# A change to a kernel

A Trainium2 kernel in raw Bass. Each change is traced through the code before it is run; then its result is given, and at the end why.

## The inputs

The reference program's inputs, by name, type and shape:

~~~text
L0_attn_x: float32 [16, 512, 128]
L0_attn_Wq: float32 [128, 128]
L0_attn_bq: float32 [128]
L0_attn_Wk: float32 [128, 128]
L0_attn_bk: float32 [128]
L0_attn_Wv: float32 [128, 128]
L0_attn_bv: float32 [128]
L0_attn_Wo: float32 [128, 128]
L0_attn_bo: float32 [128]
L0_ffn_gate_w: float32 [8, 128]
L0_ffn_w1: float32 [8, 512, 128]
L0_ffn_w2: float32 [8, 128, 512]
L0_ffn_w3: float32 [8, 512, 128]
~~~

## The kernel

This version passes the check below. Parts that the changes do not touch are left out, as marked.

~~~python
from contextlib import ExitStack
import numpy as np
import concourse.bass as bass
from concourse import mybir
P = 128
NB, L, D = 16, 512, 128
NH = 16
DK = D // NH
NT = NB * L
QC = L // P
HG = 4
NG = NH // HG
VW = 32
# ... lines 14 to 26 left out
FIRST = 2 * ROUTED * L // TK - (E - 1)
# ... lines 28 to 34 left out
BIG = 3.0e38
def layer(nc, xT, x, wqT, wkT, wvT, woT, bq, bk, bv, bo, gateT, w1T, w3T, w2T, out):
    f32, bf16, i32 = mybir.dt.float32, mybir.dt.bfloat16, mybir.dt.int32
    ALU, ACT, AXX = mybir.AluOpType, mybir.ActivationFunctionType, mybir.AxisListType.X
    q_parts_d = nc.dram_tensor("q_parts_d", [2, PARTS, DK, NH * L], bf16).ap()
    k_parts_d = nc.dram_tensor("k_parts_d", [2, KPLANES, DK, NH * L], bf16).ap()
# ... lines 41 to 46 left out
    with ctx:
# ... lines 48 to 55 left out
        pt_flat = [sb(f"probs{n}", [P, HG * QC * L]) for n in range(2)]
        PT = [t[:, :].rearrange("p (j c q) -> p j c q", j=HG, c=QC) for t in pt_flat]
        xT_sb = [sb(f"xT{n}", [D, L]) for n in range(2)]
        x_sb = sb("x", [P, QC, D])
        wq_sb, wk_sb, wo_sb = (sb(n, [D, D]) for n in ("wq", "wk", "wo"))
# ... lines 61 to 71 left out
        maxima_sb = [sb(f"{n}_maxima", [P, MB, L], bf16) for n in "qk"]
        QM, KM = ([t[:, n, :] for n in range(MB)] for t in maxima_sb)
        full = [sb(f"full_{n}", [P, L]) for n in "qk"]
        qk_parts = [sb(f"{n}_parts", [P, PARTS, L], bf16) for n in "qk"]
        VE = [sb(f"values{n}", [P, QC, NH, VW]) for n in range(2)]
# ... lines 77 to 81 left out
        TN = sb("TN", [P, NG, L // VW, VW])
        recips = sb("recips", [P, 3, NG * QC * HG])
        T1, T2 = (sb(n, [P, NG, L // VW, DK]) for n in ("T1", "T2"))
        attn = sb("attn", [P, L // VW, NG, DK])
        attnT = sb("attnT", [D, L])
# ... lines 87 to 91 left out
        LL = sb("logits", [P, 2, QC, E])
# ... lines 93 to 97 left out
        H = sb("H", [P, 2, QC, E])
# ... lines 99 to 110 left out
        XE = [sb(f"sent{n}", [P, QC, 2, ROW]) for n in range(2)]
# ... lines 112 to 125 left out
        def psum(name, banks):
            return ctx.enter_context(nc.psum_tensor(name, [P, banks, L], f32))
# ... lines 128 to 132 left out
        RING, YRING = 6, 3
# ... lines 134 to 137 left out
        XGT = [parts_flat[1][:, n * TK:(n + 1) * TK] for n in range(2)]
# ... lines 139 to 144 left out
        HH = [carve(0, at + n * FC * TK, FC * TK).rearrange("p (c q) -> p c q", c=FC) for n in range(2)]
        at += 2 * FC * TK
        YO = [carve(0, at + n * TK, TK).rearrange("p (w d) -> p w d", w=HALVES) for n in range(YRING)]
        W1T, W3T = ([t[:, :] for t in ts] for ts in (xT_sb, full))
        up_ps, lin_ps = (mx_ps[:, 2 * n:2 * n + 2, :].rearrange("p k (c q) -> p (k c) q", q=TK) for n in range(2))
        y_ps = ring_ps[1][:, 0, :]
        def tile_by_expert(first, last):
            words = (last - first) * E
            return [parts_flat[0][0:1, n * words:(n + 1) * words].rearrange("p (t e) -> p t e", e=E) for n in range(2)]
        FRING, RRING, FSTATS = 8, 7, 4
        def carve3(n):
            return carve(1, n * L, L).rearrange("p (c d) -> p c d", c=QC)
        Y0, Y1 = ([carve3(FRING * k + n) for n in range(FRING)] for k in range(2))
        RES = [regions[3][:, n * L:(n + 1) * L].rearrange("p (c d) -> p c d", c=QC) for n in range(RRING)]
        def statistics(at, words):
            first = RRING * L + FSTATS * QC * at
# ... lines 161 to 166 left out
        SUMS_HELD = len(sum_ps)
# ... lines 168 to 175 left out
        s_split, s_split_step = sem("qk_split"), sem("qk_split_step")
        s_first_split, s_first_stored = sem("first_split"), [sem(f"first_{n}_stored") for n in "qk"]
        s_cleared = sem("values_and_rows_cleared")
        s_parts_stored, STORES = [sem(f"{n}_parts_stored") for n in "qk"], (16, 16 * 3)
        s_qk_loaded, UNIT_LOADS = [sem(f"qk_loaded{n}") for n in range(2 * NG)], 16 * 2
        s_maxima_in, MAXIMA_LOADS = [sem(f"maxima_operands_loaded{n}") for n in range(MB)], 16 * 2 * 2
        s_v_step = sem("values_without_key0")
        s_mx_ready, s_mx_done = sem("mx_ready"), sem("mx_done")
        s_m_split, s_m_split_step = sem("m_split"), sem("m_split_step")
        s_m_loaded = [sem(f"m_loaded{n}") for n in range(2)]
        s_ring_ready, s_ring_done = sem("ring_ready"), sem("ring_done")
        s_pv_ready, s_acc_drained = sem("pv_ready"), sem("acc_drained")
        s_norm, s_at = sem("norm_step"), sem("attn_transposed")
        s_xb, s_ysum = sem("x_plus_bo"), sem("residual_sum")
        s_ln, s_rstd = sem("ln_step"), sem("rstd_done")
        s_rt, s_expd, s_offs = sem("route_step"), sem("expd_done"), sem("offsets_step")
        s_sent_step, s_scattered = sem("sent_x"), sem("scattered")
        s_tab, s_tab_done = sem("table_step"), sem("table_done")
        s_ends, s_pad = sem("expert_ends"), sem("padding_stored")
        s_w13, s_w2 = sem("expert_weights_in"), sem("expert_weights_out")
        s_xg = [sem(f"xg_loaded{n}") for n in range(RING)]
        s_xb_in = [sem(f"row_blocks_loaded{n}") for n in range(BRING)]
        s_turned = sem("rows_turned")
        s_up, s_lin, s_silu, s_h = sem("up_ready"), sem("lin_ready"), sem("silu_done"), sem("h_done")
        s_w_copied = sem("tile_weights_copied")
        s_y_ready, s_y = sem("y_ready"), sem("y_drained")
        s_y_out = [sem(f"y_scattered{n}") for n in range(YRING)]
        s_f_in = [sem(f"final_loaded{n}") for n in range(FRING)]
        s_f_step, s_f_rstd, s_f_sum = sem("final_step"), sem("final_rstd"), sem("final_sum")
        s_f_norm = sem("final_norm")
        s_f_stored = [sem(f"final_stored{n}") for n in range(RRING)]
        s_f_vareps = sem("final_vareps")
        UNITS, STEPS = NB * NG, 2 * QC
        PERIODS = range(-2, NB * NG)
        def is_unit(u):
# ... lines 211 to 221 stand in the diff
        for what in BEFORE:
            ring_at[what] = ring_count
            ring_count += 1
        for p in PERIODS:
            for k in range(STEPS):
                if is_unit(p):
                    ring_at["st", p, 2 * k] = ring_count
                    ring_at["st", p, 2 * k + 1] = ring_count + 1
                    ring_count += 2
                if k == 1 and is_unit(p + 1):
                    ring_at["mT", p + 1] = ring_count
                    ring_count += 1
                if (p, k) in ONCE:
                    ring_at[ONCE[p, k]] = ring_count
                    ring_count += 1
                if p > -2 and (p % NG, k) in BEHIND:
                    name, off = BEHIND[p % NG, k]
                    if is_seq(p // NG + off):
                        ring_at[name, p // NG + off] = ring_count
                        ring_count += 1
        TAIL_RING = {(1, 1): ("px", NB - 2), (5, 0): ("wo0", NB - 1), (5, 1): ("wo1", NB - 1),
                     (15, 1): ("px", NB - 1)}
        TAIL = ring_count
# ... lines 245 to 252 stand in the diff
            return s_qk_loaded[u % (2 * NG)], UNIT_LOADS * (u // (2 * NG) + 1)
        def maxima_in(u):
            return s_maxima_in[u % MB], MAXIMA_LOADS * (u // MB + 1)
        def stored(b, which):
            return s_parts_stored[which], STORES[which] * (b + 1)
        def first_stored(which):
            return s_first_stored[which], 16 * (which + 1)
        def score_rows(t, g):
            return t[0:KR, HG * g:HG * (g + 1), :]
        def score_queries(b, g):
            return q_parts_d[b % 2, :, :, HG * g * L:HG * (g + 1) * L].rearrange("t d q -> (t d) q")\
                .unsqueeze(1).to_broadcast([PARTS * DK, PARTS, HG * L])
        def score_keys(b, g):
            first = k_parts_d[b % 2, 1:1 + PARTS, :, HG * g * L:HG * (g + 1) * L]
            return bass.AP(first.tensor, first.offset, [[NH * L, PARTS * DK], [DK * NH * L, PARTS], [1, HG * L]])
        def maxima_rows(t, u, r):
            return t[u % MB][r:P:2, :]
        def maxima_queries(u):
            b, g = divmod(u, NG)
            first = q_parts_d[b % 2, 0:2, :, HG * g * L:HG * (g + 1) * L]
            return bass.AP(first.tensor, first.offset, [[L, HG], [NH * L, 2 * DK], [1, L]])
        def maxima_keys(u, r):
            b, g = divmod(u, NG)
            first = k_parts_d[b % 2, r:r + 2, :, HG * g * L:HG * (g + 1) * L]
            return bass.AP(first.tensor, first.offset, [[L, HG], [NH * L, 2 * DK], [1, L]])
        def split_no(b, which):
            return 2 * (b - 1) + which
        def split_done(b, which):
            return (s_first_split, 8 - which) if b == 0 else (s_split, split_no(b, which) + 1)
        def halves(t):
            return HALVES if t < FULL else 1
        def rows_in(t):
            return s_xg[t % RING], 16 * (t // RING + 1)
        def blocks_in(t):
            return s_xb_in[t % BRING], 16 * (P // VW) * (t // BRING + 1)
# ... lines 288 to 297 left out
        def _(sp):
            def load_xT(b):
                if is_seq(b - 2):
                    sp.wait_ge(s_ring_ready, ring_at["v1", b - 2] + 1)
                sp.dma_start(xT_sb[b % 2][:, :], xT[:, b * L:(b + 1) * L]).then_inc(s_xT[b % 2], 16)
            load_xT(0)
            sp.dma_start(wk_sb[:, :], wkT).then_inc(s_weights_qk, 16)
# ... lines 305 to 312 left out
            def by_head(planes):
                return planes.rearrange("t d (h q) -> (d h) t q", q=L)
            def load_x(b):
                if is_seq(b - 1):
                    sp.wait_ge(s_ysum, b)
                sp.dma_start(x_sb[:, :, :], x_b[b]).then_inc(s_x, 16)
            def store_parts(b, which):
                sp.wait_ge(*split_done(b, which))
                if is_seq(b - 2):
# ... lines 322 to 341 left out
            def load_qk(u):
# ... lines 343 to 346 left out
                if is_unit(u - 2 * NG):
                    sp.wait_ge(s_ring_ready, ring_at["st", u - 2 * NG, 15] + 1)
# ... lines 349 to 360 left out
            def load_weights(u, s_loaded, *weights):
                sp.wait_ge(s_ring_ready, ring_at["st", u, 15] + 1)
                words = slice(E * F // NG * (u % NG), E * F // NG * (u % NG + 1))
# ... lines 364 to 387 left out
            for p in PERIODS[1:]:
# ... lines 389 to 391 left out
                if g == 1 and is_seq(b - 1):
                    load_x(b - 1)
                if g == 1 and is_seq(b + 2):
# ... lines 395 to 468 left out
        def _(pe):
            def ring_bank(*what):
                n = ring_at[what]
                if n >= 3:
                    pe.wait_ge(s_ring_done, n - 2 if n < TAIL else n)
                return bank_of(n)
            def maxima(u, c):
                n = QC * u + c
                if n >= 1:
                    pe.wait_ge(s_mx_done, n)
                if c == 0:
                    pe.wait_ge(*maxima_in(u))
                q, k = QM[u % MB], KM[u % MB]
                for j in range(HG):
                    rows = slice(VW * j, VW * (j + 1))
                    last = nc.tensor.matmul(mx_ps[:, j, :], q[rows, P * c:P * (c + 1)], k[rows, :], start=True, stop=True)
                last.then_inc(s_mx_ready, 1)
            def scores(u, i):
                b, g = divmod(u, NG)
                h, c = HG * g + i // QC, i % QC
                bank = ring_bank("st", u, i)
                if i == 0:
                    pe.wait_ge(*qk_loaded(u))
                    pe.wait_ge(s_m_loaded[u % 2], 16 * MR * (u // 2 + 1))
                nc.tensor.matmul(bank, KS[b % 2][0:KR + MR, h, P * c:P * (c + 1)],
                                 QS[b % 2][0:KR + MR, h, :], start=True, stop=True).then_inc(s_ring_ready, 1)
            def values(u, c):
                b, g = divmod(u, NG)
                if c == 0:
                    if u > 0:
                        pe.wait_ge(s_acc_drained, u)
                    pe.wait_ge(s_v_step, 3 * (b + 1))
                pe.wait_ge(s_ring_done, ring_at["st", u, (HG - 1) * QC + c] + 1)
                for j in range(HG):
                    last = nc.tensor.matmul(acc_ps[VW * j:VW * (j + 1), 0, :], VE[b % 2][:, c, HG * g + j, :],
                                            PT[u % 2][:, j, c, :], start=(c == 0), stop=(c == QC - 1))
                if c == QC - 1:
                    last.then_inc(s_pv_ready, 1)
            def negmax_to_rows(u):
                bank = ring_bank("mT", u)
                pe.wait_ge(s_mx_done, QC * (u + 1))
                nc.tensor.transpose(bank[0:HG * QC, 0:P], rowmax[u % 2][:, :], ident[:, :])\
# ... lines 511 to 523 stand in the diff
                    pe.wait_ge(s_woh, 1)
                    nc.tensor.matmul(bank[:, 0:E], centre[:, :], gate_sb[:, :], start=True, stop=True)
                    nc.tensor.transpose(bank[:, P:2 * P], wog_sb[:, 0:D], ident[:, :])
                    last = nc.tensor.transpose(bank[:, 2 * P:3 * P], bo_sb[:, :], ident[:, :])
                elif name == "gw":
                    pe.wait_ge(s_ring_done, ring_at["gc", b] + 1)
                    for n in range(2):
                        last = nc.tensor.matmul(bank[:, E * n:E * (n + 1)], ysum[:, n, :], wvg_sb[:, D:D + E],
                                                start=True, stop=True)
                elif name in ("v0", "v1"):
                    for i in range(QC // 2):
                        c = QC // 2 * int(name[1:]) + i
                        last = nc.tensor.matmul(bank[:, (D + E) * i:(D + E) * (i + 1)], xT_sb[b % 2][:, P * c:P * (c + 1)],
                                                wvg_sb[:, :], start=True, stop=True)
                elif name in ("wo0", "wo1"):
                    pe.wait_ge(s_at, b + 1)
                    if b == 0:
                        pe.wait_ge(s_ring_done, ring_at["gw", 0] + 1)
                    for i in range(QC // 2):
                        c = QC // 2 * int(name[2:]) + i
                        last = nc.tensor.matmul(bank[:, (D + E) * i:(D + E) * (i + 1)], attnT[:, P * c:P * (c + 1)],
                                                wog_sb[:, :], start=True, stop=True)
                elif name == "px":
                    pe.wait_ge(s_rt, RT * b + 12)
                    nc.tensor.matmul(bank[:, 0:QC * E], upper[:, :], Hs[:, :, :], start=True, stop=True)
                    last = nc.tensor.matmul(bank[:, QC * E:2 * QC * E], ones[:, :], Hs[:, :, :],
                                            start=True, stop=True)
                last.then_inc(s_ring_ready, 1)
            pe.wait_ge(s_pool_const, 1)
            spare = ones[:, :].bitcast(bf16)
            for n in range(WARMING[0]):
                nc.tensor.matmul(acc_ps[:, 0, 0:2 * P], spare[:, 0:P], spare[:, :], start=True, stop=True)
            for what in BEFORE:
                behind(*what)
            for n in range(WARMING[1]):
                nc.tensor.matmul(acc_ps[:, 0, 0:2 * P], spare[:, 0:P], spare[:, :], start=True, stop=True)
            for p in PERIODS:
                b, g = divmod(p, NG)
                for k in range(STEPS):
# ... lines 563 to 582 left out
                    if p > -2 and (g, k) in BEHIND:
                        name, off = BEHIND[g, k]
                        if is_seq(b + off):
                            behind(name, b + off)
            def tile_up(t):
# ... lines 588 to 591 left out
                for c in range(FC):
                    n = P * halves(t)
                    last = nc.tensor.matmul(up_ps[:, c, 0:n], W1T[t % 2][:, P * c:P * (c + 1)], XGT[t % 2][:, 0:n],
                                            start=True, stop=True)
                last.then_inc(s_up, 1)
            def tile_lin(t):
                pe.wait_ge(s_w_copied, 2 * t + 2)
                n = P * halves(t)
                for c in range(FC):
                    if t >= 1 and c % 2 == 0:
                        pe.wait_ge(s_h, 2 * (t - 1) + c // 2 + 1)
                    last = nc.tensor.matmul(lin_ps[:, c, 0:n], W3T[t % 2][:, P * c:P * (c + 1)], XGT[t % 2][:, 0:n],
                                            start=True, stop=True)
                    if c % 2 == 1:
                        last.then_inc(s_lin, 1)
            def tile_down(t):
                if t == 0:
                    pe.wait_ge(s_tab_done, 1)
                    pe.wait_ge(s_ring_done, TAIL)
# ... lines 611 to 617 left out
                for w in range(halves(t)):
                    at = TK * (t % 2) + D * w
                    for c in range(FC):
                        if w == 0 and c % 2 == 0:
                            pe.wait_ge(s_h, 2 * t + c // 2 + 1)
                        last = nc.tensor.matmul(y_ps[:, at:at + D], HH[t % 2][:, c, P * w:P * (w + 1)],
                                                W2[:, bass.ds(expert + c * D, D)], start=(c == 0), stop=(c == FC - 1))
                last.then_inc(s_y_ready, 1)
# ... lines 626 to 640 left out
                beside(t, 1)
            for n in range(IDLE):
                nc.tensor.matmul(acc_ps[:, 0, :], KS[1][:, 0, 0:P], KS[1][:, 0, :], start=True, stop=True)
            pe.wait_ge(s_y, TILES)
            for b in range(NB):
                pe.wait_ge(s_f_in[b % FRING], 16 * 2 * (b // FRING + 1))
                if b >= SUMS_HELD:
                    pe.wait_ge(s_f_norm, b - SUMS_HELD + 1)
                for n, part in enumerate((Y0, Y1)):
                    last = nc.tensor.matmul(sum_ps[b % SUMS_HELD], ident[:, :], part[b % FRING].rearrange("p c d -> p (c d)"),
                                            start=(n == 0), stop=(n == 1))
                last.then_inc(s_f_sum, 1)
        @block.scalar
        def _(act):
            nc.scalar.dma_start(wq_sb[:, :], wqT).then_inc(s_weights_qk, 16)
            for dst, src in ((bq_sb, bq), (bk_sb, bk)):
                nc.scalar.dma_start(dst[:, :], src).then_inc(s_biases_qk, 16)
            act.wait_ge(s_pool_const, 1)
            nc.scalar.activation(warm[:, :], ones[:, 0:1], ACT.Identity).then_inc(s_warm, 1)
            act.wait_ge(s_biases_qk, 16 * 2)
            def ring_bank(*what):
                act.wait_ge(s_ring_ready, ring_at[what] + 1)
                return bank_of(ring_at[what])
            def exp_chunk(u, i):
                if i == 0 and u >= 2:
                    act.wait_ge(s_pv_ready, u - 1)
                nc.scalar.activation(PT[u % 2][:, i // QC, i % QC, :], ring_bank("st", u, i),
                                     ACT.Exp, scale=SCALE).then_inc(s_ring_done, 1)
            def negmax_rows(u):
                if u >= 2:
                    act.wait_ge(s_m_split, u - 1)
                nc.scalar.activation(negmax[u % 2][:, :], ring_bank("mT", u)[0:HG * QC, 0:P], ACT.Copy)\
                  .then_inc(s_ring_done, 1)
            def behind(name, b):
                if name == "gc":
# ... lines 676 to 686 stand in the diff
                    done = nc.scalar.activation(ysum[:, 0:2, :], bank[:, P:3 * P].rearrange("p (n d) -> p n d", n=2), ACT.Copy)
                elif name == "gw":
                    nc.scalar.activation(wog_sb[:, D:D + E], bank[:, 0:E], ACT.Copy)
                    done = nc.scalar.activation(bog_sb[:, :], bank[:, E:2 * E], ACT.Copy)
                elif name in ("v0", "v1"):
                    chunks = slice(QC // 2 * int(name[1:]), QC // 2 * (int(name[1:]) + 1))
                    if b < 2:
                        act.wait_ge(s_cleared, b + 1)
                    if b >= 2:
                        act.wait_ge(s_pv_ready, NG * (b - 1))
                    if b >= 3:
                        act.wait_ge(s_pre, 2 * (b - 2))
                    rows = bank[:, 0:QC // 2 * (D + E)].rearrange("p (c d) -> p c d", c=QC // 2)
                    nc.scalar.activation(xgate[b % 3][:, chunks, :], rows[:, :, D:D + E], ACT.Copy)
                    done = nc.scalar.activation(VE[b % 2][:, chunks, :, DK:2 * DK],
                                                rows[:, :, 0:D].rearrange("p c (h d) -> p c h d", h=NH), ACT.Copy)
                elif name in ("wo0", "wo1"):
                    chunks = slice(QC // 2 * int(name[2:]), QC // 2 * (int(name[2:]) + 1))
                    if b > 0:
                        act.wait_ge(s_ysum, b)
                        act.wait_ge(s_pre, 2 * b)
                    done = nc.scalar.activation(attn_out[:, chunks, :], bank[:, 0:QC // 2 * (D + E)]
                                                .rearrange("p (c d) -> p c d", c=QC // 2), ACT.Copy)
                elif name == "px":
                    done = nc.scalar.activation(prefix[:, :, :, :], bank[:, 0:2 * QC * E]
                                                .rearrange("p (s c e) -> p s c e", s=2, c=QC), ACT.Copy)
                done.then_inc(s_ring_done, 1)
            def magnitudes(b):
                act.wait_ge(s_logits, b + 1)
                if b > 0:
                    act.wait_ge(s_rt, RT * b)
                nc.scalar.activation(mags[:, :, :], LL[:, 0, :, :], ACT.Abs).then_inc(s_mags, 1)
            def routing_exp(b):
                act.wait_ge(s_rt, RT * b + 8)
                nc.scalar.activation(expd[:, :, :, :], dist[:, :, :, :], ACT.Exp, scale=-1.0).then_inc(s_expd, 1)
            def normed_rows(b, c):
                if c == 0:
                    act.wait_ge(s_rstd, 4 * (b + 1))
                nc.scalar.activation(XE[b % 2][:, c, 0, 0:D], ysum[:, c, :], ACT.Identity, scale=rstd[:, c:c + 1],
# ... lines 726 to 735 left out
            for what in BEFORE:
# ... lines 737 to 740 left out
            for p in PERIODS:
                b, g = divmod(p, NG)
                for k in range(STEPS):
# ... lines 744 to 750 left out
                    if p > -2 and (g, k) in BEHIND:
                        name, off = BEHIND[g, k]
                        if is_seq(b + off):
                            behind(name, b + off)
                    if g == 0 and k % 2 == 1 and is_seq(b - 2):
                        normed_rows(b - 2, k // 2)
                    if (g, k) == (0, 2) and is_seq(b - 2):
                        magnitudes(b - 2)
                    if (g, k) == (0, 6) and is_seq(b - 2):
# ... lines 760 to 764 left out
                        copy_weights(0)
            for t in range(TILES):
                if is_tile(t + 1):
                    copy_weights(t + 1)
                if t == 0:
                    magnitudes(NB - 2)
                    routing_exp(NB - 2)
                act.wait_ge(s_up, t + 1)
                if t == 0:
                    act.wait_ge(s_pv_ready, UNITS - 1)
                n = P * halves(t)
                nc.scalar.activation(SG[t % 2][:, :, 0:n], up_ps[:, :, 0:n], ACT.Silu).then_inc(s_silu, 1)
                if t == 10:
                    magnitudes(NB - 1)
                if t in (2, 16):
                    for c in range(QC):
                        normed_rows(NB - 2 if t == 2 else NB - 1, c)
                if t == 13:
                    routing_exp(NB - 1)
                for place in range(2):
                    if (t, place) in TAIL_RING:
                        behind(*TAIL_RING[t, place])
            for b in range(NB):
                act.wait_ge(s_f_rstd, 3 * (b + 1))
                if b >= RRING:
                    act.wait_ge(s_f_stored[b % RRING], 16 * (b // RRING))
                for c in range(QC):
                    last = nc.scalar.activation(RES[b % RRING][:, c, :], sum_ps[b % SUMS_HELD][:, P * c:P * (c + 1)],
                                                ACT.Identity, scale=f_rstd[:, b % FSTATS, c:c + 1],
                                                bias=f_shift[:, b % FSTATS, c:c + 1])
                last.then_inc(s_f_norm, 1)
        @block.vector
        def _(dve):
            V = nc.vector
            two_ones = float(np.array([0x3F803F80], np.uint32).view(np.float32)[0])
# ... lines 800 to 806 stand in the diff
                dve.wait_ge(s_first_split, n + 2)
                V.tensor_copy(parts[:, 1, :], exact[:, :]).then_inc(s_first_split, 1)
            def rest(which):
                exact, parts = full[which], qk_parts[which]
                dve.wait_ge(s_first_split, 6 + (which == 0))
                V.tensor_tensor(parts[:, 2, :], exact[:, :], parts[:, 1, :], ALU.subtract).then_inc(s_first_split, 1)
            lead(0)
            lead(1)
            rest(1)
            rest(0)
            V.memset(regions[3][64:P, :], two_ones).then_inc(s_ones, 1)
            def maxima(u, c):
                n = QC * u + c
                if c == 0 and u >= 2:
                    dve.wait_ge(s_ring_ready, ring_at["mT", u - 2] + 1)
                dve.wait_ge(s_mx_ready, n + 1)
                V.tensor_reduce(rowmax[u % 2][:, :].rearrange("p (j c) -> p j c", c=QC)[:, :, c], mx_ps[:, :, :], axis=AXX,
                                op=ALU.max, negate=True).then_inc(s_mx_done, 1)
            def sums_by_query(u):
                b, g = divmod(u, NG)
                if g == 0 and b > 0:
                    dve.wait_ge(s_norm, NORM * (b - 1) + 7)
                dve.wait_ge(s_pv_ready, u + 1)
                V.transpose(TN[:, g, :, :].rearrange("p c v -> p (c v)"), acc_ps[:, 0, :]).then_inc(s_acc_drained, 1)
            SUMS = TN[:, :, :, :].rearrange("p g c v -> p (g c) v")
            def second_sums(b):
                dve.wait_ge(s_acc_drained, NG * (b + 1))
                dve.wait_ge(s_norm, NORM * b)
                V.scalar_tensor_tensor(out=recips[:, 1, :], in0=SUMS[:, :, 2 * DK], scalar=1e-9, in1=SUMS[:, :, 2 * DK + 1],
                                       op0=ALU.mult, op1=ALU.max).then_inc(s_norm, 1)
            def reciprocals(b):
                dve.wait_ge(s_norm, NORM * b + 2)
                V.reciprocal(recips[:, 0, :], recips[:, 0, :]).then_inc(s_norm, 1)
            def attn_to_rows(b):
                dve.wait_ge(s_norm, NORM * (b + 1))
                if b > 0:
                    dve.wait_ge(s_ring_ready, ring_at["wo1", b - 1] + 1)
# ... lines 844 to 860 left out
            def route(rb, step):
# ... lines 862 to 864 left out
                if step in (0, 6):
# ... lines 866 to 869 left out
                    done = V.tensor_reduce(top[:, s, :], LL[:, s, :, :], axis=AXX, op=ALU.max)
                elif step in (1, 7):
                    rt(step)
                    s = step // 6
                    done = V.scalar_tensor_tensor(out=dist[:, s, :, :], in0=LL[:, s, :, :], scalar=-1.0,
                                                  in1=per_chunk(top[:, s, :]), op0=ALU.mult, op1=ALU.add)
                elif step in (2, 8):
                    rt(step)
                    done = V.scalar_tensor_tensor(out=absl[:, :, :], in0=dist[:, step // 6, :, :], scalar=0.0,
                                                  in1=rev[:, :, :], op0=ALU.is_equal, op1=ALU.mult)
                elif step in (3, 9):
                    rt(step)
                    done = V.tensor_reduce(rank[:, :], absl[:, :, :], axis=AXX, op=ALU.max)
                elif step in (4, 10):
                    rt(step)
                    done = V.tensor_tensor(H1 if step == 4 else H2, absl[:, :, :], per_chunk(rank[:, :]), ALU.is_equal)
                elif step == 5:
                    rt(step)
                    done = V.scalar_tensor_tensor(out=L2, in0=H1, scalar=-BIG, in1=L1, op0=ALU.mult, op1=ALU.add)
                elif step == 11:
                    rt(step)
                    done = V.tensor_tensor(Hs[:, :, :], H1, H2, ALU.add)
                elif step == 12:
                    dve.wait_ge(s_mags, rb + 1)
                    done = V.tensor_tensor(factor[:, :, :, :], per_choice(mags[:, :, :]),
                                           top[:, :, :].unsqueeze(3).to_broadcast([P, 2, QC, E]), ALU.max)
                elif step == 13:
                    rt(step)
                    done = V.scalar_tensor_tensor(out=kept[:, :, :, :], in0=factor[:, :, :, :], scalar=JITTER2,
                                                  in1=dist[:, :, :, :], op0=ALU.mult, op1=ALU.is_ge)
                elif step == 14:
                    rt(step)
                    dve.wait_ge(s_expd, rb + 1)
                    done = V.tensor_tensor(factor[:, :, :, :], kept[:, :, :, :], expd[:, :, :, :], ALU.mult)
                elif step == 15:
                    rt(step)
                    done = V.tensor_reduce(wsum[:, :, :], factor[:, :, :, :], axis=AXX, op=ALU.add)
                elif step == 16:
                    rt(step)
                    if is_seq(rb - 2):
                        dve.wait_ge(s_scattered, SPARE + SENT * (rb - 1))
                    done = V.reciprocal(XE[par][:, :, :, D + 1].rearrange("p c s -> p s c"), wsum[:, :, :])
                elif step == 17:
                    dve.wait_ge(s_offs, OFFS * (rb + 1))
                    done = V.tensor_tensor(place[:, :, :], prefix[:, 0, :, :], offs[:, 0:QC, :], ALU.add)
                elif step == 18:
                    rt(step)
                    done = V.tensor_tensor(factor[:, :, :, :], H[:, :, :, :], per_choice(place[:, :, :]), ALU.mult)
                elif step == 19:
                    rt(step)
                    done = V.tensor_reduce(pos[par][:, :, :], factor[:, :, :, :], axis=AXX, op=ALU.max)
                done.then_inc(s_rt, 1)
# ... lines 922 to 937 left out
            def tile_places(first, last):
                ge, gn = tile_by_expert(first, last)
                which = slice(first, last)
                def by_tile(x):
                    return x.unsqueeze(1).to_broadcast([1, last - first, E])
# ... lines 943 to 945 left out
                tb(V.tensor_tensor(ge, tile_no[:, 0:last - first].unsqueeze(2).to_broadcast([1, last - first, E]),
                                   by_tile(cum), ALU.is_ge))
                tb(V.tensor_reduce(expert[:, which], ge, axis=AXX, op=ALU.add))
            def tile_steps(first, last):
                ge, gn = tile_by_expert(first, last)
                no = tile_step[:, 0:last - first]
                tb(V.tensor_tensor(gn, ge, move.unsqueeze(1).to_broadcast([1, last - first, E]), ALU.mult))
                tb(V.tensor_reduce(no, gn, axis=AXX, op=ALU.add))
            def tile_rows(first, last, rows):
                which = slice(first, last)
                no = tile_step[:, 0:last - first]
                tb(V.tensor_tensor(no, tile_no[:, 0:last - first], no, ALU.add))
                tb(V.tensor_tensor(no, no, start[:, 0:1].to_broadcast([1, last - first]), ALU.add))
# ... lines 959 to 992 left out
            for p in PERIODS:
                b, g = divmod(p, NG)
                for k in range(STEPS):
# ... lines 996 to 999 left out
                    if is_seq(b - 1):
# ... lines 1001 to 1014 left out
                    if is_seq(b - 2) and (g, k) in ROUTE and (p, k) not in LAST_ROUTES:
                        for step in ROUTE[g, k]:
                            route(b - 2, step)
                    if (g, k) == (3, 0) and is_seq(b - 1):
# ... lines 1019 to 1079 left out
            for t in range(TILES + 1):
# ... lines 1081 to 1086 left out
                if is_tile(t - 1):
# ... lines 1088 to 1091 left out
                    for w in range(halves(t - 1)):
                        at = TK * ((t - 1) % 2) + D * w
                        row = XG[(t - 1) % RING][:, w, :]
                        last = V.scalar_tensor_tensor(out=YO[(t - 1) % YRING][:, w, :], in0=y_ps[:, at:at + D],
                                                      scalar=row[:, D + 1:D + 2], in1=row[:, 0:D],
                                                      op0=ALU.mult, op1=ALU.add)
                    last.then_inc(s_y, 1)
                if is_tile(t):
                    dve.wait_ge(s_silu, t + 1)
                    n = P * halves(t)
                    for s in range(2):
                        part = slice(FC // 2 * s, FC // 2 * (s + 1))
# ... lines 1104 to 1122 left out
        def _(pool):
            G = nc.gpsimd
            step_of = [0]
            def cst(ins):
                step_of[0] += 1
                ins.then_inc(s_pool_const, 1)
                pool.wait_ge(s_pool_const, step_of[0])
            cst(G.memset(ones[:, :], 1.0))
            cst(G.affine_select(out=ident[:, :], in_=ones[:, :], compare_op=ALU.is_equal, fill=0.0, base=0,
                                pattern=[[-1, P]], channel_multiplier=1))
            cst(G.affine_select(out=upper[:, :], in_=ones[:, :], compare_op=ALU.is_gt, fill=0.0, base=0,
                                pattern=[[1, P]], channel_multiplier=-1))
            cst(G.tensor_scalar(centre[:, :], ident[:, :], -1.0 / D, 2.0, ALU.add, ALU.mult))
            cst(G.memset(minushalf[:, :], -0.5))
            cst(G.iota(rev[:, :, :], pattern=[[0, QC], [-1, E]], base=E, channel_multiplier=0,
                       allow_small_or_imprecise_dtypes=True))
            cst(G.iota(eoff[:, :], pattern=[[REGION // 64, E]], base=0, channel_multiplier=0,
                       allow_small_or_imprecise_dtypes=True))
            cst(G.tensor_scalar(eoff[:, :], eoff[:, :], 64.0, None, ALU.mult))
            cst(G.iota(partition[:, :], pattern=[[0, 1]], base=0, channel_multiplier=1,
                       allow_small_or_imprecise_dtypes=True))
            cst(G.tensor_scalar(notkey0[:, :], partition[:, :], 0.0, None, ALU.is_gt))
            cst(G.iota(dest[:, :, :], pattern=[[NT, 2], [P, QC]], base=0, channel_multiplier=1,
                       allow_small_or_imprecise_dtypes=True))
            cst(G.iota(tile_no[:, :], pattern=[[1, TILES]], base=0, channel_multiplier=0,
                       allow_small_or_imprecise_dtypes=True))
            cst(G.memset(padrow[:, :], 0.0))
            cst(G.memset(padrow[:, D:D + 1].bitcast(i32), SKIP))
            G.memset(rank[:, :], 0.0).then_inc(s_const, 1)
            def split_negmax(u):
                pool.wait_ge(s_ring_done, ring_at["mT", u] + 1)
                if u >= 2:
                    pool.wait_ge(s_m_loaded[u % 2], 16 * MR * (u // 2))
                G.tensor_copy(negmax_parts[u % 2][:, 0, :], negmax[u % 2][:, :]).then_inc(s_m_split_step, 1)
                pool.wait_ge(s_m_split_step, u + 1)
                G.tensor_tensor(negmax_parts[u % 2][:, 1, :], negmax[u % 2][:, :], negmax_parts[u % 2][:, 0, :],
                                ALU.subtract).then_inc(s_m_split, 1)
# ... lines 1160 to 1166 stand in the diff
                G.tensor_copy(parts[:, 0, :], exact[:, :]).then_inc(s_split_step, 1)
                pool.wait_ge(s_split_step, 3 * n + 1)
                G.tensor_tensor(exact[:, :], exact[:, :], parts[:, 0, :], ALU.subtract).then_inc(s_split_step, 1)
            def split_rest(b, which):
                n = split_no(b, which)
                exact, parts = full[which], qk_parts[which]
                pool.wait_ge(s_split_step, 3 * n + 2)
                G.tensor_copy(parts[:, 1, :], exact[:, :]).then_inc(s_split_step, 1)
                pool.wait_ge(s_split_step, 3 * n + 3)
                G.tensor_tensor(parts[:, 2, :], exact[:, :], parts[:, 1, :], ALU.subtract).then_inc(s_split, 1)
            def values_with_bias(b):
                VEb = VE[b % 2]
                pool.wait_ge(s_ring_done, ring_at["v1", b] + 1)
                if b == 0:
                    pool.wait_ge(s_weights, s_weights_last)
                G.tensor_tensor(VEb[:, :, :, 0:DK], VEb[:, :, :, DK:2 * DK],
                                bv_sb[:, :].rearrange("p (h d) -> p h d", h=NH).unsqueeze(1)
                                           .to_broadcast([P, QC, NH, DK]), ALU.add).then_inc(s_v_step, 1)
            def values_without_key0(b):
                VEb = VE[b % 2]
                pool.wait_ge(s_v_step, 3 * b + 1)
                G.tensor_scalar(VEb[:, 0, :, DK:2 * DK], VEb[:, 0, :, 0:DK], notkey0[:, 0:1], None,
                                ALU.mult).then_inc(s_v_step, 1)
                G.tensor_copy(VEb[:, 1:QC, :, DK:2 * DK], VEb[:, 1:QC, :, 0:DK]).then_inc(s_v_step, 1)
            SUMS = TN[:, :, :, :].rearrange("p g c v -> p (g c) v")
            z = SUMS[:, :, 2 * DK]
            product, second, inverse2 = (recips[:, n, :] for n in range(3))
            def by_head(t):
                return t[:, :, :, :].rearrange("p g c d -> p (g c) d")
            def per_head(n):
                return recips[:, n, :].unsqueeze(2).to_broadcast([P, NG * L // VW, DK])
            def product_of_sums(b):
                pool.wait_ge(s_norm, NORM * b + 1)
                G.tensor_tensor(product, second, z, ALU.mult).then_inc(s_norm, 1)
            def normalise_second(b):
# ... lines 1202 to 1221 left out
            def residual(b):
                pool.wait_ge(s_ring_done, ring_at["wo1", b] + 1)
# ... lines 1224 to 1253 left out
            def finish_sent(b):
# ... lines 1255 to 1260 left out
                G.tensor_scalar(dest[:, :, :], dest[:, :, :], float(L), None, ALU.add).then_inc(s_sent_step, 1)
            def count_rows(b):
                pool.wait_ge(s_ring_done, ring_at["px", b] + 1)
# ... lines 1264 to 1286 left out
                cst(G.tensor_scalar(VE[n][:, 0, :, 2 * DK + 1], VE[n][:, 0, :, 2 * DK + 1], notkey0[:, 0:1],
                                    None, ALU.mult))
                G.memset(XE[n][:, :, :, :], 0.0).then_inc(s_cleared, 1)
            def beside_reduction(p, w):
                if is_unit(p + 2):
                    pool.wait_ge(s_mx_ready, QC * (p + 2) + w + 1)
            def chunk(n):
                return n // QC, range(n % QC, n % QC + 1)
            def scatter_chunk(b, n):
                if is_seq(b):
                    scatter(b, *chunk(n))
            pool.wait_ge(*split_done(0, 0))
            clear(0)
            clear(1)
            values_with_bias(0)
            values_without_key0(0)
            split_lead(1, 0)
            split_rest(1, 0)
            beside_reduction(-1, 1)
            split_negmax(0)
            split_lead(1, 1)
            split_rest(1, 1)
            for p in PERIODS[2:]:
                b, g = divmod(p, NG)
                if p == 2:
                    store_spare_rows()
                if g == 0:
                    beside_reduction(p, 0)
                    if is_seq(b + 2):
                        split_lead(b + 2, 0)
                    beside_reduction(p, 1)
                    if is_unit(p + 1):
                        split_negmax(p + 1)
                    scatter_chunk(b - 3, 0)
                    beside_reduction(p, 2)
# ... lines 1322 to 1332 stand in the diff
                    beside_reduction(p, 1)
                    if is_unit(p + 1):
                        split_negmax(p + 1)
                    if is_seq(b - 1):
                        product_of_sums(b - 1)
                    scatter_chunk(b - 3, 3)
                    beside_reduction(p, 2)
                    if is_seq(b - 1):
                        normalise_second(b - 1)
                    beside_reduction(p, 3)
                    if is_seq(b - 1):
                        normalise_first(b - 1)
                    scatter_chunk(b - 3, 4)
                elif g == 2:
                    beside_reduction(p, 0)
                    if is_seq(b - 1):
                        normalised_sum(b - 1)
                    scatter_chunk(b - 3, 5)
                    beside_reduction(p, 1)
                    if is_unit(p + 1):
                        split_negmax(p + 1)
                    if is_seq(b - 2):
                        count_rows(b - 2)
                    beside_reduction(p, 2)
                    if is_seq(b + 2):
                        split_rest(b + 2, 1)
                    scatter_chunk(b - 3, 6)
                    beside_reduction(p, 3)
                    if is_seq(b - 1):
                        add_bo(b - 1)
                    scatter_chunk(b - 3, 7)
                else:
                    beside_reduction(p, 0)
                    if is_seq(b - 1):
                        residual(b - 1)
# ... lines 1368 to 1370 left out
                    if is_seq(b + 1):
                        values_with_bias(b + 1)
                    beside_reduction(p, 2)
                    if is_seq(b + 1):
                        values_without_key0(b + 1)
                    beside_reduction(p, 3)
                    if is_seq(b - 1):
# ... lines 1378 to 1428 left out
def kernel(**inputs):
# ... lines 1430 to 1452 left out
    return r.results[0]["out"].reshape(NB, L, D)
~~~

## The check

Each version is built for the chip and then run in the instruction-level simulator with its race detector on. The run must end, and the outputs must be finite and agree with the reference within bounds. A version can fail by a data race, a semaphore race, a deadlock, NaN or inf, wrong values, a read of memory that it has not written, or a refusal by the build. The simulator fills memory that was never written with NaN and refuses most reads of bytes that still belong to an earlier tile.

## Change 1, to the kernel above

~~~diff
--- before.py
+++ after.py
@@ -211,11 +211,11 @@
             return 0 <= u < UNITS
         def is_seq(b):
             return 0 <= b < NB
-        BEHIND = {(0, 3): ("k1", 2), (1, 3): ("v0", 1), (1, 5): ("v1", 1), (1, 7): ("px", -2),
-                  (2, 5): ("wo0", -1), (2, 7): ("wo1", -1), (3, 3): ("q0", 3), (3, 5): ("q1", 3), (3, 7): ("k0", 3)}
-        BEFORE = (("q0", 0), ("q1", 0), ("k0", 0), ("k1", 0))
+        BEHIND = {(0, 3): ("k0", 2), (0, 5): ("k1", 2), (0, 7): ("k2", 2), (1, 3): ("v0", 1), (1, 5): ("v1", 1), (1, 7): ("px", -2),
+                  (2, 5): ("wo0", -1), (2, 7): ("wo1", -1), (3, 3): ("q0", 3), (3, 5): ("q1", 3), (3, 7): ("q2", 3)}
+        BEFORE = (("q0", 0), ("q1", 0), ("q2", 0), ("k0", 0), ("k1", 0), ("k2", 0))
         ONCE = {(-2, 1): ("gc", 0), (-2, 2): ("gw", 0), (-2, 3): ("v0", 0), (-2, 4): ("v1", 0), (-2, 5): ("q0", 1),
-                (-2, 6): ("q1", 1), (-2, 7): ("k0", 1), (-1, 0): ("k1", 1)}
+                (-2, 6): ("q1", 1), (-2, 7): ("q2", 1), (-1, 0): ("k0", 1), (-1, 1): ("k1", 1), (-1, 2): ("k2", 1)}
         ROUTE = {(0, 0): range(0, 3), (0, 2): range(3, 6), (0, 4): range(6, 9), (1, 0): range(9, 10), (1, 4): range(10, 13),
                  (2, 0): range(13, 16), (2, 4): range(16, 19), (3, 0): range(19, 20)}
         ring_at, ring_count = {}, 0
@@ -245,8 +245,9 @@
         for what in TAIL_RING.values():
             ring_at[what] = ring_count
             ring_count += 1
-        def half(name):
-            return slice(L // 2 * int(name[1]), L // 2 * (int(name[1]) + 1))
+        def third(name):
+            edges = (0, 176, 344, L)
+            return slice(edges[int(name[1])], edges[int(name[1]) + 1])
         def bank_of(n):
             return ring_ps[n % 3 if n < TAIL else 2][:, 0, :]
         def qk_loaded(u):
@@ -511,13 +512,13 @@
                   .then_inc(s_ring_ready, 1)
             def behind(name, b):
                 bank = ring_bank(name, b)
-                if name in ("q0", "q1", "k0", "k1"):
+                if name in ("q0", "q1", "q2", "k0", "k1", "k2"):
                     if name == "q0":
                         pe.wait_ge(s_xT[b % 2], 16 * (b // 2 + 1))
                         if b == 0:
                             pe.wait_ge(s_weights_qk, s_weights_qk_last)
-                    last = nc.tensor.matmul(bank[:, 0:L // 2], (wq_sb if name[0] == "q" else wk_sb)[:, :],
-                                            xT_sb[b % 2][:, half(name)], start=True, stop=True)
+                    last = nc.tensor.matmul(bank[:, third(name)], (wq_sb if name[0] == "q" else wk_sb)[:, :],
+                                            xT_sb[b % 2][:, third(name)], start=True, stop=True)
                 elif name == "gc":
                     pe.wait_ge(s_weights, s_weights_last)
                     pe.wait_ge(s_const, 1)
@@ -676,11 +677,11 @@
                     act.wait_ge(s_weights, s_weights_last)
                     nc.scalar.activation(wog_sb[:, 0:D], wo_sb[:, :], ACT.Copy, scale=0.5).then_inc(s_woh, 1)
                 bank = ring_bank(name, b)
-                if name in ("q0", "q1", "k0", "k1"):
+                if name in ("q0", "q1", "q2", "k0", "k1", "k2"):
                     which = int(name[0] == "k")
                     if b > 0:
                         act.wait_ge(*split_done(b - 1, which))
-                    done = nc.scalar.activation(full[which][:, half(name)], bank[:, 0:L // 2], ACT.Identity,
+                    done = nc.scalar.activation(full[which][:, third(name)], bank[:, third(name)], ACT.Identity,
                                                 bias=(bq_sb, bk_sb)[which][:, 0:1])
                 elif name == "gc":
                     nc.scalar.activation(wvg_sb[:, D:D + E], bank[:, 0:E], ACT.Copy)
@@ -800,7 +801,7 @@
             V.memset(regions[2][64:P, :], two_ones).then_inc(s_ones, 1)
             def lead(which):
                 exact, parts, n = full[which], qk_parts[which], 3 * which
-                dve.wait_ge(s_ring_done, ring_at[("q1", "k1")[which], 0] + 1)
+                dve.wait_ge(s_ring_done, ring_at[("q2", "k2")[which], 0] + 1)
                 V.tensor_copy(parts[:, 0, :], exact[:, :]).then_inc(s_first_split, 1)
                 dve.wait_ge(s_first_split, n + 1)
                 V.tensor_tensor(exact[:, :], exact[:, :], parts[:, 0, :], ALU.subtract).then_inc(s_first_split, 1)
@@ -1160,7 +1161,7 @@
             def split_lead(b, which):
                 n = split_no(b, which)
                 exact, parts = full[which], qk_parts[which]
-                pool.wait_ge(s_ring_done, ring_at[("q1", "k1")[which], b] + 1)
+                pool.wait_ge(s_ring_done, ring_at[("q2", "k2")[which], b] + 1)
                 pool.wait_ge(*stored(b - 1, which))
                 if b == 1:
                     pool.wait_ge(*first_stored(which))
@@ -1322,11 +1323,11 @@
                     if is_seq(b + 2):
                         split_rest(b + 2, 0)
                     beside_reduction(p, 3)
-                    if is_seq(b + 2):
-                        split_lead(b + 2, 1)
                     scatter_chunk(b - 3, 1)
                 elif g == 1:
                     beside_reduction(p, 0)
+                    if is_seq(b + 2):
+                        split_lead(b + 2, 1)
                     if is_seq(b - 2):
                         finish_sent(b - 2)
                     scatter_chunk(b - 3, 2)
~~~

### Trace

1. Diff, in order.
 - `BEHIND`, `BEFORE` and `ONCE` give three ring entries per projection: `k0..k2` at (0,3),(0,5),(0,7), `q0..q2` at (3,3),(3,5),(3,7). This alters `ring_at`, `ring_count` and `TAIL`.
 - `half` becomes `third`, with edges 0, 176, 344, 512.
 - The PE matmul writes `bank[:, third(name)]` of `ring_ps`.
 - The ACT copy reads that slice into `full[which]`.
 - DVE `lead` waits for `q2`/`k2` of sequence 0.
 - Pool `split_lead` waits for `q2`/`k2` of b.
 - The Pool call `split_lead(b + 2, 1)` moves from the end of g == 0 to g == 1, after `beside_reduction(p, 0)`.

2. Does every sequence get each entry exactly once? Sequence 0 has six entries from `BEFORE`, numbers 0 to 5. Sequence 1 has `q0,q1,q2` at (-2,5..7) and `k0,k1,k2` at (-1,0..2). At p = -1, b = -1 and g = 3, so offset 3 gives q of sequence 2. At p = 0, offset 2 gives k of sequence 2. At p = 51 (b = 12, g = 3) q reaches 15. At p = 52 (b = 13, g = 0) k reaches 15, and `is_seq` stops b = 14. No name is missing or doubled. `p > -2` keeps p = -2 out of `BEHIND`.

3. Do new keys coincide with other entries? `ONCE` at (-1,0), (-1,1), (-1,2) avoids `BEHIND` (3,3), (3,5), (3,7). At (-1,1) it meets `mT` of unit 0. The numbering loop places `mT` first, then `ONCE`. The PE and ACT loop lines that must follow that order (563 to 582, 744 to 750) are left out. No printed line contradicts the order, so this remains an unprinted dependency.

4. Shapes. Widths are 176, 168 and 168, total 512. The last slice ends at byte 2048, inside one 2 KiB bank. `xT_sb[b % 2][:, third(name)]` has the same width as the output. Offsets 176 and 344 in fp32 are 4-byte aligned. The Trainium skill's PSUM page says that `start` clears written-bits of the whole bank on the touched quadrants, not data. Each third has its own ring number and no group stays open in it, so that clear harms nothing. The columns ACT reads are exactly those the matmul overwrote.

5. PSUM reuse across engines. Can PE write one third while ACT reads another in the same bank? For n = 3 (`k0`, 0) PE waits `s_ring_done` >= 1, which means entry 0 is drained, and takes bank 0. For n = 5 it waits for 3, so entry 2 is drained. Consecutive entries use different `ring_ps` tensors. In the tail, bank 2 is taken only after `s_ring_done` >= n, and `tile_down` waits for `TAIL` before using bank 1. No expression needs a particular `TAIL % 3`. Closed by `pe.wait_ge(s_ring_done, n - 2 if n < TAIL else n)`.

6. Can the splitter read `full` before its last third? DVE waits for `ring_at["q2", 0] + 1` = 3 and `ring_at["k2", 0] + 1` = 6. Pool waits for `q2`/`k2` of b. ACT is strict FIFO and its increments follow the copies, so the earlier thirds are complete as well. Nothing is read short.

7. Can ACT overwrite `full` early? Every third with b > 0 executes `act.wait_ge(*split_done(b - 1, which))`. For `q0` of sequence 1 this is `s_first_split` >= 8, and for k it is 7. DVE counts lead(0) 1 to 3, lead(1) 4 to 6, rest(1) 7, rest(0) 8, which matches. For `k0` of sequence 2 the wait is `s_split` >= split_no(1,1)+1 = 2, given by `split_rest(1, 1)`. The last, `k0` of 15, waits for 28, given by `split_rest(14, 1)` in Pool period 50, before ACT period 52.

8. Does `xT_sb` live long enough? `load_xT(b)` waits for `v1` of b-2. For sequence 2, `k2` is issued in period 0 and `v1` in period 5. The skill states that matmuls complete in program order, so readiness of `v1` covers the later-placed `k2` too.

9. Does moving the Pool call disturb the split counts? The order stays lead(b+2,0), rest(b+2,0), lead(b+2,1), rest(b+2,1), the last in g == 2. For b = 0, n runs 2 then 3: step waits are 7 and 8 (in lead and rest) then 9 for n = 2, and 10, 11, 12 for n = 3. Each step value is reached by one increment path only. `split_lead(2, 1)` still waits `stored(1, 1)` before rewriting `parts[:, 0, :]`.

10. Is there a cycle in steady state? In period 1 Pool first waits `s_mx_ready` >= 13, then `k2` of 2, issued at (0,7). Between (0,3) and (0,7) PE needs ring drains by ACT, DVE's `s_mx_done` for the maxima, and score operands already requested. Negative maxima of unit 1 come from `split_negmax(1)` in Pool period 0, which precedes the moved call. `k0` of 2 needs `split_rest(1, 1)`, run before the Pool loop. Leaving the call at period 0 would have waited on (0,7) at that point; its new position follows it. At p = 52 the pattern is the same with `k2` of 15 at (52,7), and `split_rest(15, 1)` follows in period 54.

11. Is there a cycle at the start? Pool runs lead(1,0), waiting for `q2` of 1 at (-2,7), which ACT drains after `s_first_split` 8 from DVE. Then `beside_reduction(-1, 1)` waits `s_mx_ready` >= 6, and `split_negmax(0)` waits for `mT` 0. PE's `mT` 0 waits `s_mx_done` >= 4, from DVE alone. Of the splits, `k1`, `k2` of 1 need only the first. `q0` of 2 at (-1,3) needs `s_split` >= 1 from `split_rest(1, 0)`, which Pool issues before any wait on period -1. The chain ends at DVE and the loads, so it does not loop.

12. Pool neighbours of the moved call: `beside_reduction(p, 0)` before and `finish_sent(b - 2)` after. The call touches only `full[1]` and `qk_parts[1]`. The split's producer and consumer pairs keep their `s_split_step` waits, which the skill requires between Pool instructions when cores differ. `finish_sent` is merely later, and its consumers wait on counters. Leftover uses of `half`, or of `q1`/`k1` as last part, could exist only in unprinted lines. None is printed.

13. Weighing. The riskiest new access is Pool's read of `full[1]` in the moved `split_lead`, closed by the wait for `ring_at["k2", b] + 1`. The start-up order at (-1,1) depends on unprinted lines, which is a residual risk. No printed line yields a race, cycle or uncovered column, so the forecast is a pass.

Verdict before the run: it passes the check (chance of passing: 83 in 100).

### Result

The version passed the check. It also gave the right result on a Trainium2 chip.

## Why change 1 passed

A near version failed with a data race:

~~~text
RaceCondition: Single-core race (core 0)
READ(xT0_sb) without proper synchronization with prior op WRITE(xT0_sb) that updates xT_loaded0 to 32, but this READ only waited on xT_loaded0 >= 16. The prior op is SDMA packets on HWDGE queue of SP (qSPDynamicHW) engines 0,1,2,3,4,5,6,7,8,9,10,11,12,13,14,15 (#32 on engine 0).
Prior Instruction I-96 :  SP DMACopy wait:S[ring_ready]>=10 out=[dt.float32@xT0_sb_set:[[512, 128], [1, 512]]] in=[dt.float32@xT_set+1024:[[8192, 128], [1, 512]]] queue=qSPDynamicHW mode=Copy oob_is_err=True cce_op=AluOpType.bypass single_packet=False ant_dge_precooked=True  update:S[xT_loaded0]+=16
[cut]
~~~

From that version to this one:

~~~diff
--- before.py
+++ after.py
@@ -212,9 +212,9 @@
         def is_seq(b):
             return 0 <= b < NB
-        BEHIND = {(0, 3): ("k1", 2), (0, 5): ("k2", 2), (1, 3): ("v0", 1), (1, 5): ("v1", 1), (1, 7): ("px", -2),
-                  (2, 3): ("q0", 3), (2, 5): ("wo0", -1), (2, 7): ("wo1", -1), (3, 3): ("q1", 3), (3, 5): ("q2", 3), (3, 7): ("k0", 3)}
+        BEHIND = {(0, 3): ("k0", 2), (0, 5): ("k1", 2), (0, 7): ("k2", 2), (1, 3): ("v0", 1), (1, 5): ("v1", 1), (1, 7): ("px", -2),
+                  (2, 5): ("wo0", -1), (2, 7): ("wo1", -1), (3, 3): ("q0", 3), (3, 5): ("q1", 3), (3, 7): ("q2", 3)}
         BEFORE = (("q0", 0), ("q1", 0), ("q2", 0), ("k0", 0), ("k1", 0), ("k2", 0))
         ONCE = {(-2, 1): ("gc", 0), (-2, 2): ("gw", 0), (-2, 3): ("v0", 0), (-2, 4): ("v1", 0), (-2, 5): ("q0", 1),
-                (-2, 6): ("q1", 1), (-2, 7): ("q2", 1), (-1, 0): ("k0", 1), (-1, 2): ("k1", 1), (-1, 3): ("k2", 1)}
+                (-2, 6): ("q1", 1), (-2, 7): ("q2", 1), (-1, 0): ("k0", 1), (-1, 1): ("k1", 1), (-1, 2): ("k2", 1)}
         ROUTE = {(0, 0): range(0, 3), (0, 2): range(3, 6), (0, 4): range(6, 9), (1, 0): range(9, 10), (1, 4): range(10, 13),
                  (2, 0): range(13, 16), (2, 4): range(16, 19), (3, 0): range(19, 20)}
@@ -1324,9 +1324,9 @@
                         split_rest(b + 2, 0)
                     beside_reduction(p, 3)
-                    if is_seq(b + 2):
-                        split_lead(b + 2, 1)
                     scatter_chunk(b - 3, 1)
                 elif g == 1:
                     beside_reduction(p, 0)
+                    if is_seq(b + 2):
+                        split_lead(b + 2, 1)
                     if is_seq(b - 2):
                         finish_sent(b - 2)
~~~

The most fragile point is which entry carries the input wait. In PE's `behind`, only `if name == "q0":` runs `pe.wait_ge(s_xT[b % 2], 16 * (b // 2 + 1))`. The other five thirds of a sequence read `xT_sb[b % 2]` on the strength of that earlier PE wait, so every sequence needs its `q0` first.

Here `(3, 3): ("q0", 3)` applies at p = -1, where b = -1 and g = 3. It gives `q0` of sequence 2, which waits for 32. `q1`, `q2` and the k thirds follow it.

The near version had `(2, 3): ("q0", 3)`. For sequence 2 that slot is p = -2, which `p > -2` excludes, and `ONCE` had no replacement. So `q0` of sequence 2 was never numbered or issued. `q1` still ran at p = -1, k = 3, behind only the 16 waited for by sequence 0.

The message matches. I-96 is SP's load into `xT0_sb`, waiting `ring_ready` >= 10. That is `v1` of sequence 0, ring number 9, plus one, so the load is for sequence 2 and raises the counter to 32. The cut message does not name the reader; it is likely the matmul for `q1` of sequence 2.

The deciding rule comes from the code and the message: a read that relies on the load's own semaphore must be ordered behind that load's full count.

The trace in hindsight. Step 2 decided it: it placed q of sequence 2 at p = -1 and noted that `p > -2` drops p = -2. It did not connect this with the `s_xT` wait that only `q0` carries. Step 8 checked when `xT_sb` may be overwritten, not whether it has been loaded. The real risk was therefore closed only in part.

Step 3 rested on left-out PE and ACT loop lines. The score operands in step 10 and the unprinted uses of `half` in step 12 were also assumed. The simulator pass settles those doubts for the build and the simulator, and the separate chip run gave the right result.

To carry over. When a schedule table is re-slotted and one entry carries the load wait for its whole group, check that this entry is still issued first for every sequence, above all the one whose slot falls at the excluded first period.
